# A change to a kernel

A Trainium2 kernel in raw Bass. Each change is traced through the code before it is run; then its result is given, and at the end why.

## The inputs

The reference program's inputs, by name, type and shape:

~~~text
x: float32 [16, 128, 256]
ctx_2048: float32 [16, 128, 256]
mask_BxSxS2_ff0: float32 [16, 128, 128]
g_xattn: float32 [4]
g_ffn: float32 [4]
L0_xattn_Wq: float32 [512, 256]
L0_xattn_Wk: float32 [256, 64]
L0_xattn_Wv: float32 [256, 64]
L0_xattn_Wsk: float32 [256, 64]
L0_xattn_Wsv: float32 [256, 64]
L0_xattn_Wo: float32 [256, 256]
L0_ffn_router_w: float32 [8, 256]
L0_ffn_w1: float32 [8, 256, 128]
L0_ffn_w2: float32 [8, 256, 128]
L0_ffn_w3: float32 [8, 128, 256]
L1_xattn_gamma: float32 []
L1_ffn_gate_w: float32 [8, 256]
L1_ffn_expert_w: float32 [8, 256, 256]
L1_ffn_expert_b: float32 [8, 256]
L2_xattn_wq: float32 [256, 256]
L2_xattn_bq: float32 [256]
L2_xattn_wk: float32 [256, 256]
L2_xattn_bk: float32 [256]
L2_xattn_wv: float32 [256, 256]
L2_xattn_bv: float32 [256]
L2_xattn_wo: float32 [256, 256]
L2_xattn_bo: float32 [256]
L2_ffn_factors: float32 [8, 256, 256]
L2_ffn_bias: float32 [256]
L3_ffn_w12: float32 [8, 256, 256]
L3_ffn_w3: float32 [8, 256, 128]
L3_ffn_router_w: float32 [8, 256]
L3_ffn_expert_bias: float32 [8]
L3_ffn_sw1: float32 [1024, 256]
L3_ffn_sw2: float32 [1024, 256]
L3_ffn_sw3: float32 [256, 1024]
~~~

## The kernel

This version passes the check below. Parts that the changes do not touch are left out, as marked.

~~~python
import numpy as np
from contextlib import ExitStack
import concourse.bass as bass
from concourse import mybir
F32 = mybir.dt.float32
BF16 = mybir.dt.bfloat16
U32 = mybir.dt.uint32
ALU = mybir.AluOpType
ACT = mybir.ActivationFunctionType
AX = mybir.AxisListType
NB = 16
T = 128
C = 256
NC = C // 128
# ... lines 15 to 26 left out
TOP_E = 8
class Flag:
    def __init__(self, sem, per, credit=0, base=0):
        self.sem, self.per, self.credit = sem, per, base + credit
        self.given = credit
    def at(self, item, k):
        return item * self.per + (k + self.credit)
def bass_program(nc, a, out, n_stages=8):
    ctx = ExitStack()
    with ctx:
        def sb(name, shape, dt=F32):
            return ctx.enter_context(nc.sbuf_tensor(name, shape, dt))
        def sem(name):
            return ctx.enter_context(nc.semaphore(name))
        def flag(name, per, credit=0):
            return Flag(sem(name), per, credit)
        psum = ctx.enter_context(nc.psum_tensor("psum", [128, 8 * 512], F32))
        def bank(n, k=1):
            return psum[:, 512 * n:512 * (n + k)]
        x = sb("x", [128, NB, C])
        ident = sb("ident", [128, 128])
        identb = sb("identb", [128, 128], BF16)
        gates = sb("gates", [128, 9])
# ... lines 50 to 52 left out
        x_done = Flag(sem("x_done"), 1)
# ... lines 54 to 58 left out
        xn = sb("xn", [128, 2, 2, C])
# ... lines 60 to 63 left out
        w0x = w_attn[:, 0:768].rearrange("p (c n) -> p c n", c=NC)
        w0c = w_attn[:, 768:1536].rearrange("p (c n) -> p c n", c=NC)
        w0o = w_attn[0:64, 1536:2560].rearrange("p (g n) -> p g n", g=G0)
# ... lines 67 to 70 left out
        q_f = sb("q_f", [128, 2, C])
        kv_f = sb("kv_f", [128, 2, 2, 128])
# ... lines 73 to 81 left out
        PT = sb("PT", [128, 12 * 512])
        rden = sb("rden", [128, 512])
        bc_sb = sb("bc_sb", [128, 512])
# ... lines 85 to 91 stand in the diff
        w3e = arena[:, 6144:10240].rearrange("p (c n) -> p c n", c=NC)
        w7a = arena[:, 0:8192].rearrange("p (e c v m) -> p e c v m", e=16, c=NC, v=2)
        w7b = arena[:, 8192:12288].rearrange("p (e n) -> p e n", e=16)
        wr = sb("wr", [128, 3, NC, TOP_E])
        iota8 = sb("iota8", [128, TOP_E])
# ... lines 97 to 99 left out
        staging = PT[:, 0:4096]
# ... lines 101 to 114 left out
        sil = sb("sil", [128, 2, 2 * T])
        hT = sb("hT", [128, 2, 2 * T])
        qop = ext0[0:96, 0:4096].rearrange("p (s h n) -> p s h n", s=2, h=8)
# ... lines 118 to 124 stand in the diff
        mxr2 = sb("mxr2", [128, 2, 8])
        mxp2 = sb("mxp2", [128, 2, 3, 8], BF16)
        gg = sb("gg", [128, 1])
# ... lines 128 to 143 left out
        qxT = sb("qxT", [128, NC, T], BF16)
        q_tmp = sb("q_tmp", [128, C])
        qpad = sb("qpad", [128, 16, 32])
# ... lines 147 to 160 stand in the diff
        qoT = sb("qoT", [128, NC, T], BF16)
        eb_f = PT[0:96, 0:2048]
        eb_r = PT[0:96, 2048:4096]
        eb_b = PT[0:96, 4096:5120].bitcast(BF16)
        kscr = nc.dram_tensor("kscr", (NB, 3, 128, C), BF16, kind="Internal").ap()
# ... lines 166 to 180 left out
        def give(eng, keys):
            for key in keys:
                fl = f.get(key)
                if fl and fl.given and (key[1], fl.given) not in given:
                    given.add((key[1], fl.given))
                    eng.sem_inc(fl.sem, fl.given)
        LN = [("stats", 1, 0), ("mv", 1, 0), ("veps", 1, 0), ("rstd", 1, 0), ("xn", 1, 0)]
        stage_flags(0, [
# ... lines 189 to 195 stand in the diff
            names = LN + [("xnT_psum", 1, 0), ("xnT", 1, 0), ("y", n, 2 if s in (1, 7) else 0),
                          ("acc", {1: 8, 3: 16, 5: 1, 7: 9}[s], {1: 2, 3: 8, 5: 2, 7: 2}[s])]
# ... lines 198 to 201 left out
            if s in (1, 7):
                names += [("up", n, 0), ("silu", n, 0), ("h", n, 2)]
# ... lines 204 to 212 stand in the diff
                             ("mxT_psum", 1, 0), ("mxT", 1, 0), ("st", 2, 0), ("p", 2, 2), ("pv", 1, 0), ("rden", 1, 0), ("on", 1, 0),
                             ("oquant", 6, 0), ("oT_psum", 1, 0), ("oT", 1, 0), ("y", 1, 0), ("fin", 2, 0)])
# ... lines 215 to 217 left out
        ends[0] = (x_done.sem, NB)
        for s in (1, 3, 5, 7):
            fl = f[s, "acc"]
            ends[s] = (fl.sem, fl.at(NB // 2, 0))
        for n, s in enumerate((2, 4, 6)):
            ends[s] = (x_done.sem, NB * (n + 2))
        block = ctx.enter_context(nc.Block())
        def items(eng, front, back, n=NB, unroll=2):
            front(0, 0, 0)
            with eng.Fori(0, n // unroll - 1) as i:
                for u in range(unroll):
                    back(i * unroll + u, u % 2, lambda v=u: front(i * unroll + (v + 1), (v + 1) % 2, i + (v + 1) // 2))
            for b in range(n - unroll, n):
                nxt = (lambda v=b: front(v + 1, (v + 1) % 2, (v + 1) // 2)) if b + 1 < n else (lambda: None)
                back(b, b % 2, nxt)
        def plain(eng):
            eng.sem_inc(waited, 1)
# ... lines 235 to 244 left out
        def ln_stats(s, dve, b, slot, i4):
            F = lambda n: f[s, n]
            nc.vector.bn_stats(stats[:, i4], x[:, b]).then_inc(F("stats").sem, 1)
            dve.wait_ge(F("stats").sem, F("stats").at(b, 1))
            plain(dve)
            nc.vector.bn_aggr(mv[:, i4], stats[:, i4]).then_inc(F("mv").sem, 1)
# ... lines 251 to 253 left out
            nc.vector.tensor_scalar(out_, x[:, b], mv[:, i4, 0:1], rstd[:, i4], ALU.subtract, ALU.mult).then_inc(F("xn").sem, 1)
        def rstd_step(st, pool):
            F = lambda n: f[st, n]
            def rs(b, s):
                pool.wait_ge(F("mv").sem, F("mv").at(b, 1))
                plain(pool)
                nc.gpsimd.tensor_scalar(veps[:, s], mv[:, s, 1:2], EPS_LN, None, ALU.add).then_inc(F("veps").sem, 1)
                pool.wait_ge(F("veps").sem, F("veps").at(b, 1))
                nc.gpsimd.tensor_tensor(rstd[:, s], veps[:, s], minus_half[:], ALU.pow).then_inc(F("rstd").sem, 1)
            return rs
        def pool_stage(st, pool):
            rs = rstd_step(st, pool)
            step = 4 if st % 2 else 2
            with pool.Fori(0, NB // step) as i:
                for u in range(step):
                    rs(i * step + u, u)
        def split3(V, eng, src, dst, res, fl, item, k0=0):
# ... lines 271 to 273 left out
            eng.wait_ge(fl.sem, fl.at(item, k0 + 1))
            V.tensor_tensor(res, src, dst(0), ALU.subtract).then_inc(fl.sem, 1)
            eng.wait_ge(fl.sem, fl.at(item, k0 + 2))
            if V is nc.gpsimd:
                plain(eng)
# ... lines 279 to 292 stand in the diff
            def wait(n, b, k):
                dve.wait_ge(F(n).sem, F(n).at(b, k))
            def split(b, s):
                P = F("parts")
                qv = q_f[:, s].rearrange("p (h d) -> p h d", d=D0)
# ... lines 298 to 300 left out
                V.tensor_copy(qp(0, 3), qv.unsqueeze(2).to_broadcast([128, H0, 3, D0])).then_inc(P.sem, 1)
# ... lines 302 to 304 left out
                V.tensor_copy(kp(0), kf).then_inc(P.sem, 1)
                V.tensor_copy(kp(1), kf)
                V.tensor_copy(kp(5), kf)
                dve.wait_ge(P.sem, P.at(b, 1))
                V.tensor_tensor(rv, qv, qp(0, 1).rearrange("p h o d -> p h (o d)"), ALU.subtract).then_inc(P.sem, 1)
                dve.wait_ge(P.sem, P.at(b, 2))
                V.tensor_tensor(kr, kf, kp(0), ALU.subtract).then_inc(P.sem, 1)
                dve.wait_ge(P.sem, P.at(b, 3))
                V.tensor_copy(qp(1, 2), rv.unsqueeze(2).to_broadcast([128, H0, 2, D0])).then_inc(P.sem, 1)
                dve.wait_ge(P.sem, P.at(b, 4))
                V.tensor_copy(kp(2), kr)
                V.tensor_copy(kp(3), kr).then_inc(P.sem, 1)
                dve.wait_ge(P.sem, P.at(b, 5))
                V.tensor_tensor(qp(5, 1).rearrange("p h o d -> p h (o d)"), rv, qp(1, 1).rearrange("p h o d -> p h (o d)"), ALU.subtract)
                dve.wait_ge(P.sem, P.at(b, 6))
                V.tensor_tensor(kp(4), kr, kp(3), ALU.subtract).then_inc(P.sem, 1)
# ... lines 321 to 324 left out
                V.tensor_copy(vv[:, 0:2], kvv).then_inc(P.sem, 1)
            def finish(p):
                wait("pv", p, 1)
                V.reciprocal(rden[64:72], bank(3)[64:72]).then_inc(F("rden").sem, 1)
                wait("bc_psum", p, 1)
                V.tensor_copy(bc_sb[0:64], bank(1)[0:64]).then_inc(F("bc").sem, 1)
                wait("bc", p, 1)
                V.tensor_tensor(oT0[:].rearrange("p g (b q) -> p b g q", b=NQB), bank(3)[0:64].rearrange("p (b g q) -> p b g q", b=NQB, g=G0),
                                bc_sb[0:64].rearrange("p (b g q) -> p b g q", b=NQB, g=G0), ALU.mult).then_inc(F("oT").sem, 1)
            def update(p):
                wait("y", p, 1)
                V.scalar_tensor_tensor(x[:, p], bank(2)[:, 0:C], gates[:, 0:1], x[:, p], ALU.mult, ALU.add).then_inc(x_done.sem, 1)
            def first():
# ... lines 338 to 344 stand in the diff
                    w = 2 * KEYS_Q[qb][1]
                    wait("sq", b, k + 1)
                    src = bank(4 + 2 * (k % 2), 2).rearrange("p (e c) -> p e c", e=2)[:, :, 0:m * w].rearrange("p e (j w) -> p e j w", w=w)
                    V.tensor_reduce(mx0[:, qb, j:j + m].rearrange("p j e -> p e j"), src, axis=AX.X, op=ALU.max, negate=True).then_inc(F("mx").sem, 1)
                wait("mx", b, 6)
                split3(V, dve, mx0[:].rearrange("p q j e -> p (q j e)"), lambda r: mxp0[:, r], mxr0[:], F("mparts"), b)
                if n is not None:
                    ln_apply(0, dve, n, 1 - s, xn[:, 1 - s, 0])
                wait("mxT_psum", b, 1)
                V.tensor_copy(mxq0[0:96, :], bank(2).bitcast(BF16)[0:96, 0:128]).then_inc(F("mxT").sem, 1)
# ... lines 355 to 359 left out
            def last(p, s):
                finish(p)
                update(p)
            pipeline(dve, first, body, last)
        def s0_act(act):
            F = lambda n: f[0, n]
            A = nc.scalar
            def wait(n, b, k):
                act.wait_ge(F(n).sem, F(n).at(b, k))
            def copy_xnT(b, s):
                wait("xnT_psum", b, 1)
                A.copy(xnT[:, s, :, 0:T], bank(0)[:, 0:C].rearrange("p (c t) -> p c t", c=NC)).then_inc(F("xnT").sem, 1)
            def copy_qkv(b, s):
                wait("qkv_psum", b, 1)
                A.activation(q_f[:, s], bank(0)[:, 128:384], ACT.Copy, scale=float(D0) ** -0.5).then_inc(F("qkv").sem, 1)
                A.copy(kv_f[:, s], bank(0).rearrange("p (c k) -> p c k", c=4)[:, 0:4:3, :]).then_inc(F("qkv").sem, 1)
# ... lines 376 to 382 stand in the diff
                    wait("qT_psum", b, k + 1)
                    src = bank(1 + (k + 1) % 2).bitcast(BF16).rearrange("p (j g b q) -> p j b g q", j=2, g=G0, b=NQB)
                    A.copy(qT0[:, 2 * k], src[:, 0])
                    A.copy(qT0[:, 2 * k + 1], src[:, 1]).then_inc(F("qkT").sem, 1)
                for k in range(6):
                    wait("st", b, k + 1)
                    A.activation(PT[:, 1024 * k:1024 * (k + 1)], bank(4 + 2 * (k % 2), 2), ACT.Exp).then_inc(F("p").sem, 1)
# ... lines 390 to 395 left out
        def s0_pe(pe):
            F = lambda n: f[0, n]
            MM = nc.tensor.matmul
            def wait(n, b, k):
                pe.wait_ge(F(n).sem, F(n).at(b, k))
            def transpose_xn(b, s):
                wait("xn", b, 1)
# ... lines 403 to 413 left out
            def values(b, s, blocks):
                for qb in blocks:
                    ks = [qb] if qb < 2 else [2 * qb - 2, 2 * qb - 1]
                    wait("p", b, ks[-1] + 1)
                    for hk in range(HK0):
                        for k in ks:
                            t = MM(bank(3)[0:72, 128 * qb:128 * (qb + 1)], v0[:, s, FILLS_T[k][1], 72 * hk:72 * (hk + 1)],
                                   PT[:].rearrange("p (k e j r) -> p k e j r", k=6, e=2, j=4)[:, k, hk % 2, hk // 2],
                                   start=(qb == 0 and hk == 0), stop=(hk == HK0 - 1 and k == ks[-1]), skip_group_check=True)
                if blocks[-1] == NQB - 1:
                    t.then_inc(F("pv").sem, 1)
            def spread(p):
                wait("rden", p, 1)
                MM(bank(1)[0:64], sel0[64:72], rden[64:72], start=True, stop=True).then_inc(F("bc_psum").sem, 1)
# ... lines 428 to 438 left out
            base = [0, 128, 256, 512]
# ... lines 440 to 446 stand in the diff
                kb, qa = bank(1).bitcast(BF16), bank(2).bitcast(BF16)
                pe.wait_ge(P.sem, P.at(b, 7))
# ... lines 449 to 483 left out
                    t.then_inc(F("sq").sem, 1)
# ... lines 485 to 488 left out
                nc.tensor.transpose(bank(2).bitcast(BF16)[0:96, 0:128], mxp0[:].rearrange("p a r -> p (a r)"), identb[:]).then_inc(F("mxT_psum").sem, 1)
# ... lines 490 to 508 left out
                    t.then_inc(F("st").sem, 1)
# ... lines 510 to 517 left out
            def first():
                transpose_xn(0, 0)
                project(0, 0, 0)
            def last(p, s):
                values(p, s, (0, 1, 2, 3))
                spread(p)
                output(p)
# ... lines 525 to 535 left out
            pe.wait_ge(F("xn").sem, F("xn").at(2 * p + 1, 1))
# ... lines 537 to 553 left out
        def bc(ap, shape):
# ... lines 555 to 621 left out
        def glu_pe(st, pe):
            F = lambda n: f[st, n]
            MM = nc.tensor.matmul
            wa, wb, n = (w1a, w1b, 8) if st == 1 else (w7a, w7b, 16)
            def front(p, s, turn):
                ff_front_pe(st, pe, p, s)
# ... lines 628 to 653 left out
        def glu_act(st, act):
            F = lambda n: f[st, n]
            n = 8 if st == 1 else 16
            def front(p, s, turn):
                ff_front_act(st, act, p, s)
            def back(p, s, nxt):
                for j in range(n):
                    if j == 1:
                        router_act(st, act, p)
                    act.wait_ge(F("up").sem, F("up").at(p, j + 1))
                    act.wait_ge(F("h").sem, F("h").at(p, j - 1))
                    nc.scalar.activation(sil[:, j % 2], bank(2 + j % 2)[:, 0:256], ACT.Silu).then_inc(F("silu").sem, 1)
                    if j == n // 2:
                        nxt()
            items(act, front, back, n=NB // 2)
        def glu_dve(st, dve):
# ... lines 670 to 672 left out
            def front(p, s, turn):
                ff_front_dve(st, dve, p, s)
# ... lines 675 to 700 left out
        def s3_pe(pe):
            F = lambda n: f[3, n]
            MM = nc.tensor.matmul
            def front(p, s, turn):
                ff_front_pe(3, pe, p, s)
# ... lines 706 to 718 left out
        def s3_act(act):
            def front(p, s, turn):
                ff_front_act(3, act, p, s)
            def back(p, s, nxt):
                router_act(3, act, p)
                nxt()
            items(act, front, back, n=NB // 2)
        def s3_dve(dve):
            F = lambda n: f[3, n]
            def front(p, s, turn):
                ff_front_dve(3, dve, p, s)
# ... lines 730 to 743 left out
        def s5_pe(pe):
            F = lambda n: f[5, n]
            def front(p, s, turn):
                ff_front_pe(5, pe, p, s)
            def back(p, s, nxt):
                pe.wait_ge(F("xnT").sem, F("xnT").at(p, 1))
                nxt()
                pe.wait_ge(F("acc").sem, F("acc").at(p, -1))
                for u in range(2):
                    for c in range(NC):
                        t = nc.tensor.matmul(bank(2 + s)[:, C * u:C * (u + 1)], xnT[:, s, c, T * u:T * (u + 1)], fsum[:, c], start=(c == 0), stop=(c == NC - 1))
                t.then_inc(F("y").sem, 1)
            items(pe, front, back, n=NB // 2)
        def s5_act(act):
            def front(p, s, turn):
                ff_front_act(5, act, p, s)
            def back(p, s, nxt):
                nxt()
            items(act, front, back, n=NB // 2)
        def s5_dve(dve):
            F = lambda n: f[5, n]
            V = nc.vector
            def front(p, s, turn):
                ff_front_dve(5, dve, p, s)
            def back(p, s, nxt):
                nxt()
                xs = x[:, bass.ds(2 * p, 2)]
                V.tensor_tensor(xs, xs, fb[:].unsqueeze(1).to_broadcast([128, 2, C]), ALU.add).then_inc(F("bias").sem, 1)
                dve.wait_ge(F("bias").sem, F("bias").at(p, 1))
                dve.wait_ge(F("y").sem, F("y").at(p, 1))
                V.scalar_tensor_tensor(xs, bank(2 + s).rearrange("p (u c) -> p u c", u=2), gs5[:], xs, ALU.mult, ALU.add).then_inc(F("acc").sem, 1)
            items(dve, front, back, n=NB // 2)
        POS_Q, POS_K = (0, 1, 0, 1, 0, 2), (0, 0, 1, 1, 2, 0)
        def s2_sp(sp):
            F = lambda n: f[2, n]
# ... lines 779 to 788 stand in the diff
            for u in range(2):
# ... lines 790 to 815 stand in the diff
                                    axis=AX.X, op=ALU.max, negate=True).then_inc(F("mx").sem, 1)
# ... lines 817 to 851 stand in the diff
                    else:
                        wait("mx", b, k - 1)
                    qt, h0 = k // 2, 4 * (k % 2)
# ... lines 855 to 865 stand in the diff
                        wait("mx", b, 3 + k)
                    else:
                        wait("p", b, k - 1)
                    for j in range(2):
                        h = 2 * k + j
                        for lt in range(2):
                            o = bank(4 + 2 * (k % 2) + j)[:, 256 * lt:256 * (lt + 1)]
# ... lines 873 to 894 stand in the diff
            def settle(k):
                dve.wait_ge(fl.sem, fl.at(item, k0 + k))
            V.tensor_reduce(sc[:, 0:1], src, axis=AX.X, op=ALU.max, apply_absolute_value=True).then_inc(fl.sem, 1)
            settle(1)
            V.tensor_scalar(sc[:, 1:2], sc[:, 0:1], 1.0 / 127.0, 1e-8, ALU.mult, ALU.max).then_inc(fl.sem, 1)
            settle(2)
            V.reciprocal(sc[:, 2:3], sc[:, 1:2]).then_inc(fl.sem, 1)
            settle(3)
            V.tensor_scalar(tmp, src, sc[:, 2:3], 127.0, ALU.mult, ALU.min).then_inc(fl.sem, 1)
            settle(4)
            V.tensor_scalar(tmp, tmp, -127.0, MAGIC, ALU.max, ALU.add).then_inc(fl.sem, 1)
# ... lines 906 to 952 left out
                    sp.wait_ge(F("pv").sem, F("pv").at(i * 2 + u, 1))
                    load(i * 2 + (u + 2), u)
        def s4_dve(dve):
            F = lambda n: f[4, n]
            V = nc.vector
            def wait(n, b, k):
                dve.wait_ge(F(n).sem, F(n).at(b, k))
            def front(b, s, turn):
# ... lines 961 to 970 left out
            def back(b, s, nxt):
                for k in range(2):
                    wait("sq", b, k + 1)
                    V.tensor_reduce(mx4[:, 8 * k:8 * k + 8], bank(4 + 2 * k, 2).rearrange("p (h l) -> p h l", h=8), axis=AX.X, op=ALU.max, negate=True).then_inc(F("mx").sem, 1)
# ... lines 975 to 977 left out
                V.tensor_copy(mxq4[0:48, :], bank(3).bitcast(BF16)[0:48, 0:128]).then_inc(F("mxT").sem, 1)
                nxt()
                wait("pv", b, 1)
                pv = bank(3)[:, 0:272].rearrange("p (r d) -> p r d", d=17)
                V.reciprocal(rden[:, 0:16], pv[:, :, 16]).then_inc(F("rden").sem, 1)
                wait("rden", b, 1)
                ov = o_n[:].rearrange("p q h -> p (q h)")
                V.tensor_tensor(ov.rearrange("p (h d) -> p h d", d=16), pv[:, :, 0:16], rden[:, 0:16].unsqueeze(2).to_broadcast([128, 16, 16]), ALU.mult).then_inc(F("on").sem, 1)
# ... lines 986 to 996 left out
        def s4_act(act):
            F = lambda n: f[4, n]
            A = nc.scalar
            def wait(n, b, k):
                act.wait_ge(F(n).sem, F(n).at(b, k))
            def front(b, s, turn):
                wait("xT_psum", b, 1)
                A.copy(qxT[:], bank(0).bitcast(BF16)[:, 0:256].rearrange("p (c t) -> p c t", c=2)).then_inc(F("xT").sem, 1)
                wait("k_psum", b, 1)
                for g in range(4):
                    A.activation(kT4[:, s, g], bank(2)[:, 128 * g:128 * (g + 1)], ACT.Identity, bias=bkc[:, g:g + 1]).then_inc(F("k").sem, 1)
                wait("qT_psum", b, 1)
                A.copy(qT4[:, s], bank(0).rearrange("p (g t) -> p g t", g=4)).then_inc(F("qT").sem, 1)
            def back(b, s, nxt):
                nxt()
                for k in range(2):
                    wait("st", b, k + 1)
                    A.activation(PT[:, 1024 * k:1024 * (k + 1)], bank(4 + 2 * k, 2), ACT.Exp).then_inc(F("p").sem, 1)
                wait("oT_psum", b, 1)
                A.copy(qoT[:], bank(3).bitcast(BF16)[:, 512:768].rearrange("p (c t) -> p c t", c=2)).then_inc(F("oT").sem, 1)
            items(act, front, back)
        def s4_pe(pe):
            F = lambda n: f[4, n]
            MM = nc.tensor.matmul
            def wait(n, b, k):
                pe.wait_ge(F(n).sem, F(n).at(b, k))
            def front(b, s, turn):
# ... lines 1024 to 1043 left out
            def back(b, s, nxt):
# ... lines 1045 to 1053 left out
                    t.then_inc(F("sq").sem, 1)
                wait("mparts", b, 4)
                plain(pe)
                nc.tensor.transpose(bank(3).bitcast(BF16)[0:48, 0:128], mxp4[:].rearrange("p r h -> p (r h)"), identb[:]).then_inc(F("mxT_psum").sem, 1)
# ... lines 1058 to 1067 left out
                    t.then_inc(F("st").sem, 1)
                nxt()
                ptv = PT[:, 0:2048].rearrange("p (r g q) -> p r g q", r=4, g=4)
                pvo = bank(3)[:, 0:272].rearrange("p (h d) -> p h d", d=17)
# ... lines 1072 to 1076 left out
                t.then_inc(F("pv").sem, 1)
# ... lines 1078 to 1098 left out
        def s6_dve(dve):
            F = lambda n: f[6, n]
            def front(b, s, turn):
                ln_stats(6, dve, b, None, s)
                ln_apply(6, dve, b, s, xn[:, s, 0])
            def back(b, s, nxt):
                nxt()
                dve.wait_ge(F("y").sem, F("y").at(b, 1))
                nc.vector.scalar_tensor_tensor(x[:, b], bank(4 + s)[:, 0:C], gates[:, 3:4], x[:, b], ALU.mult, ALU.add).then_inc(x_done.sem, 1)
            items(dve, front, back)
        def s6_act(act):
            F = lambda n: f[6, n]
            def front(b, s, turn):
                act.wait_ge(F("s_psum").sem, F("s_psum").at(b, 1))
                nc.scalar.activation(sgm[:, s], bank(2 + s).rearrange("p (n m) -> p n m", n=2), ACT.Sigmoid, scale=float(T) ** -0.5).then_inc(F("s").sem, 1)
            def back(b, s, nxt):
                nxt()
            items(act, front, back)
        def s6_pe(pe):
            F = lambda n: f[6, n]
            MM = nc.tensor.matmul
            def front(b, s, turn):
                pe.wait_ge(F("xn").sem, F("xn").at(b, 1))
                pe.wait_ge(F(f"ctx_loaded{s}").sem, F(f"ctx_loaded{s}").at(turn, 32))
                for n in range(2):
                    t = MM(bank(2 + s)[:, C * n:C * (n + 1)], xn[:, s, 0, 128 * n:128 * (n + 1)], cnat[:, s], start=True, stop=True)
                t.then_inc(F("s_psum").sem, 1)
            def back(b, s, nxt):
                nxt()
                pe.wait_ge(F("s").sem, F("s").at(b, 1))
                pe.wait_ge(x_done.sem, b + (3 * NB - 1))
                for n in range(2):
                    t = MM(bank(4 + s)[:, 0:C], ctxT[:, s, n], sgm[:, s, n], start=(n == 0), stop=(n == 1))
                t.then_inc(F("y").sem, 1)
# ... lines 1133 to 1136 left out
        def ctx_pipeline(pool, fetch):
            rs = rstd_step(0, pool)
# ... lines 1139 to 1157 left out
        def _(sp):
# ... lines 1159 to 1168 left out
            if n_stages > 3:
                stage_over(sp, 3)
                sp.dma_start(staging[:, 0:1024], a["w4n"]).then_inc(w_loaded[4], 16)
            if n_stages > 4:
# ... lines 1173 to 1177 left out
                sp.dma_start(staging, a["w5"]).then_inc(w_loaded[5], 16)
# ... lines 1179 to 1183 left out
            sp.dma_start(out, x[:]).then_inc(done, 16)
            sp.wait_ge(done, 16)
# ... lines 1186 to 1192 stand in the diff
            for t, name in ((ext0, "ext0"), (mxq0, "mxq0"), (ohq0, "ohq0"), (sel2, "sel2")):
                act.dma_start(t[:], a[name].bitcast(BF16)).then_inc(loaded_c, 16)
# ... lines 1195 to 1198 left out
            act.wait_ge(loaded_c, LOADS_0)
            A = nc.scalar
            A.activation(gates[:, 0:8], gates[:, 0:8], ACT.Tanh).then_inc(gates_ready, 1)
# ... lines 1202 to 1209 left out
        def _(dve):
            V = nc.vector
            dve.wait_ge(loaded_c, LOADS_0)
# ... lines 1213 to 1228 left out
            G = prep_w
# ... lines 1230 to 1237 left out
            V.tensor_tensor(ebias[64:96], eb_r[64:96], eb_b[64:96], ALU.subtract).then_inc(G.sem, 1)
            dve.wait_ge(G.sem, 4)
# ... lines 1240 to 1244 left out
            V.tensor_tensor(gg[:], gates[:, 1:2], gates[:, 8:9], ALU.mult).then_inc(G.sem, 1)
            dve.wait_ge(G.sem, 5)
# ... lines 1247 to 1259 left out
                s4_weights_dve(dve)
                s4_dve(dve)
# ... lines 1262 to 1268 stand in the diff
                s6_dve(dve)
            if n_stages > 7:
# ... lines 1271 to 1273 left out
        def _(pool):
            pool.wait_ge(zero_ready, 1)
            if n_stages > 2:
                def fetch(b, u):
                    pool.dma_start(cnat[:, u], a["ctx"][:, b]).then_inc(c_in[u], 16)
                fetch(0, 0)
                fetch(1, 1)
# ... lines 1281 to 1287 stand in the diff
            pe.wait_ge(prep_w.sem, 5)
            give(pe, [(1, "y")])
            s0_pe(pe)
            for s, prog in enumerate((None, lambda: glu_pe(1, pe), lambda: s2_pe(pe), lambda: s3_pe(pe), lambda: (s4_weights_pe(pe), s4_pe(pe)),
                                      lambda: s5_pe(pe), lambda: s6_pe(pe), lambda: glu_pe(7, pe))):
                if 0 < s < n_stages:
# ... lines 1294 to 1298 left out
                    if s == 5:
                        pe.wait_ge(prep_w.sem, 6)
# ... lines 1301 to 1307 stand in the diff
        return ((u + 0x7FFF + ((u >> 16) & 1)) >> 16).astype(np.uint16)
    def back(bits):
        return (bits.astype(np.uint32) << 16).view(np.float32)
    def chunks(w):
        return np.ascontiguousarray(w.reshape(NC, 128, -1).transpose(1, 0, 2))
# ... lines 1313 to 1322 left out
    sel = np.zeros((128, 64), np.float32)
# ... lines 1324 to 1359 left out
    d["w7"] = np.ascontiguousarray(np.concatenate(units(np.concatenate([w12[:, :, :128], s1]), np.concatenate([w12[:, :, 128:], s2]), down), 1))
    d["wr"] = np.ascontiguousarray(np.stack([chunks(inp[n].T) for n in ("L0_ffn_router_w", "L1_ffn_gate_w", "L3_ffn_router_w")], 1))
    d["iota8"] = np.ascontiguousarray(np.broadcast_to(np.arange(8, dtype=np.float32), (128, 8)))
    d["sbias"] = np.ascontiguousarray(np.broadcast_to(inp["L3_ffn_expert_bias"], (128, 8)))
    eb = np.zeros((96, TOP_E * C), np.float32)
# ... lines 1365 to 1373 stand in the diff
    d["sel2"] = bf16(sel)
    wk = np.zeros((C, 4, 4, 32), np.float32)
    wk[..., :16] = inp["L2_xattn_wk"].T.reshape(C, 4, 4, 16)
    d["wkT"] = np.ascontiguousarray(chunks(wk.reshape(C, -1)).reshape(128, NC, 4, 128))
    bk = np.zeros((4, 4, 32), np.float32)
# ... lines 1379 to 1385 left out
    sel = np.zeros((96, 16, 128), np.float32)
# ... lines 1387 to 1406 left out
~~~

## The check

Each version is built for the chip and then run in the instruction-level simulator with its race detector on. The run must end, and the outputs must be finite and agree with the reference within bounds. A version can fail by a data race, a semaphore race, a deadlock, NaN or inf, wrong values, a read of memory that it has not written, or a refusal by the build. The simulator fills memory that was never written with NaN and refuses most reads of bytes that still belong to an earlier tile.

## Change 1, to the kernel above

~~~diff
--- before.py
+++ after.py
@@ -85,7 +85,8 @@
         sel0 = sb("sel0", [128, 64])
         o_n = sb("o_n", [128, NQB, 64])
         oT0 = sb("oT0", [64, G0, T])
-        arena = sb("arena", [128, 10240 + 3840])
+        arena = sb("arena", [128, 10240 + 3904])
+        tail = arena[:, 10240:]
         v0 = arena[:, 10240:14080].rearrange("p (s c w) -> p s c w", s=2, c=3)
         w1a = arena[:, 0:4096].rearrange("p (e c v m) -> p e c v m", e=TOP_E, c=NC, v=2)
         w1b = arena[:, 4096:6144].rearrange("p (e n) -> p e n", e=TOP_E)
@@ -118,7 +119,12 @@
         kop = q_parts[:].rearrange("p s h r -> p (s h r)")[0:96].rearrange("p (s h n) -> p s h n", s=2, h=8)
         xparts = sb("xparts", [128, 2, 3, C], BF16)
         xres = sb("xres", [128, C])
-        vT2 = sb("vT2", [128, 2, 2, 8, 17])
+        v_raw = sb("v_raw", [128, 2, 2 * 128])
+        v2a = tail[:, 0:1344].rearrange("p (s l w) -> p s l w", s=2, l=2)
+        v2b = tail[:, 1344:3904].rearrange("p (s l w) -> p s l w", s=2, l=2)
+        rd2 = sb("rd2", [68, C])
+        sel2s = sb("sel2s", [68, 128])
+        v2_ready = sem("v2_ready")
         sel2 = sb("sel2", [96, 8, 128], BF16)
         mxq2 = sb("mxq2", [96, C], BF16)
         mx2 = sb("mx2", [128, 2, 8])
@@ -147,14 +153,14 @@
         qT4 = qT0[:].rearrange("p j b g q -> p (j b g q)").bitcast(F32).rearrange("p (s g t) -> p s g t", s=2, g=4)
         kT4 = k_parts[:].rearrange("p s c h r -> p (s c h r)").bitcast(F32).rearrange("p (s g t) -> p s g t", s=2, g=4)
         v4 = sb("v4", [128, 2, 16, 17])
-        mskq = sb("mskq", [128, 2, T])
-        mskT = sb("mskT", [128, 2, T])
+        mskq = q_f[:, 0].rearrange("p (s t) -> p s t", s=2)
+        mskT = q_f[:, 1].rearrange("p (s t) -> p s t", s=2)
         mxq4 = sb("mxq4", [96, 128], BF16)
         mx4 = sb("mx4", [128, 16])
         mxr4 = sb("mxr4", [128, 16])
         mxp4 = sb("mxp4", [128, 3, 16], BF16)
         osc = sb("osc", [128, 4])
-        fsum = sb("fsum", [128, NC, C])
+        fsum = kv_f[:].rearrange("p s c k -> p (s c k)").rearrange("p (c n) -> p c n", c=NC)
         fb = sb("fb", [128, C])
         gs5 = sb("gs5", [128, 1])
         qo = sb("qo", [128, C], BF16)
@@ -189,7 +195,7 @@
             ("ctx_loaded0", 16, 0), ("ctx_loaded1", 16, 0),
             ("stats", 1, 0), ("mv", 1, 0), ("veps", 1, 0), ("rstd", 1, 0), ("xn", 1, 0), ("xnT_psum", 1, 0), ("xnT", 1, 0),
             ("qkv_psum", 1, 0), ("qkv", 2, 0), ("parts", 8, 0), ("kT_psum", 1, 0), ("qT_psum", 2, 0), ("qkT", 3, 0),
-            ("v", 2, 0), ("sq", 6, 0), ("mx", 6, 0), ("mparts", 4, 0), ("mxT_psum", 1, 0), ("mxT", 1, 0),
+            ("sq", 6, 0), ("mx", 6, 0), ("mparts", 4, 0), ("mxT_psum", 1, 0), ("mxT", 1, 0),
             ("st", 6, 0), ("p", 6, 2), ("pv", 1, 0), ("rden", 1, 0), ("bc_psum", 1, 0), ("bc", 1, 0), ("oT", 1, 0), ("y", 1, 0)])
         def ff_flags(s):
             n = {1: 8, 3: 4, 5: 1, 7: 16}[s]
@@ -204,9 +210,9 @@
             stage_flags(s, names, NB // 2)
         ff_flags(1)
         stage_flags(2, LN + [("parts", 5, 0), ("q_stored0", 16, 0), ("q_stored1", 16, 0), ("q_loaded0", 96, 0), ("q_loaded1", 96, 0),
-                             ("k_loaded0", 112, 0), ("k_loaded1", 112, 0),
+                             ("k_loaded0", 96, 0), ("k_loaded1", 96, 0), ("v_loaded0", 16, 0), ("v_loaded1", 16, 0), ("v", 1, 0),
                              ("sq", 4, 0), ("mx", 4, 0), ("mparts", 4, 0), ("mxT_psum", 1, 0), ("mxT", 1, 0), ("st", 4, 0), ("p", 4, 2),
-                             ("pv", 1, 0), ("rden", 1, 0), ("on", 1, 0), ("y", 1, 0)])
+                             ("pv", 1, 0), ("rden", 1, 0), ("bc_psum", 1, 0), ("bc", 1, 0), ("on", 1, 0)])
         ff_flags(3)
         stage_flags(4, LN + [("ctx_loaded0", 48, 0), ("ctx_loaded1", 48, 0), ("quant", 6, 0), ("xT_psum", 1, 0), ("xT", 1, 0), ("q_psum", 1, 0), ("k_psum", 1, 0),
                              ("qdve", 3, 0), ("k", 4, 0), ("qT_psum", 1, 0), ("qT", 1, 0), ("sq", 2, 0), ("mx", 2, 0), ("mparts", 4, 0),
@@ -279,14 +285,17 @@
             V.tensor_copy(dst(1), res).then_inc(fl.sem, 1)
             eng.wait_ge(fl.sem, fl.at(item, k0 + 3))
             V.tensor_tensor(dst(2), res, dst(1), ALU.subtract).then_inc(fl.sem, 1)
-        def pipeline(eng, first, body, last):
+        def pipeline(eng, first, body, last, ahead=1):
             first()
-            body(None, 0, 1, 0, 0)
-            with eng.Fori(0, NB // 2 - 1) as i:
+            body(None, 0, ahead, 0, ahead // 2, 0)
+            loops = (NB - 1 - ahead) // 2
+            with eng.Fori(0, loops) as i:
                 for u in range(2):
-                    body(i * 2 + u, i * 2 + (u + 1), i * 2 + (u + 2), (u + 1) % 2, i + 1)
-            body(NB - 2, NB - 1, None, 1, None)
-            last(NB - 1, 1)
+                    body(i * 2 + u, i * 2 + (u + 1), i * 2 + (u + 1 + ahead), (u + 1) % 2, i + (1 + u + ahead) // 2, i + (1 + u) // 2)
+            for b in range(2 * loops + 1, NB):
+                n = b + ahead if b + ahead < NB else None
+                body(b - 1, b, n, b % 2, n and n // 2, b // 2)
+            last(NB - 1, (NB - 1) % 2)
         def s0_dve(dve):
             F = lambda n: f[0, n]
             V = nc.vector
@@ -338,7 +347,7 @@
                 ln_stats(0, dve, 0, None, 0)
                 ln_apply(0, dve, 0, 0, xn[:, 0, 0])
                 split(0, 0)
-            def body(p, b, n, s, turn):
+            def body(p, b, n, s, turn, turn_b):
                 if n is not None:
                     ln_stats(0, dve, n, None, 1 - s)
                 for k, (qb, j, m) in enumerate(FILLS_Q):
@@ -376,7 +385,7 @@
             def first():
                 copy_xnT(0, 0)
                 copy_qkv(0, 0)
-            def body(p, b, n, s, turn):
+            def body(p, b, n, s, turn, turn_b):
                 wait("kT_psum", b, 1)
                 A.copy(kT0[:], bank(1).bitcast(BF16).rearrange("p (j c t) -> p j c t", j=4, c=2)).then_inc(F("qkT").sem, 1)
                 for k in range(2):
@@ -440,7 +449,7 @@
             def ext(hk, qb, c, k0, n):
                 o = 768 * hk + base[qb] + c * KEYS_T[qb] + k0
                 return ext0[:, o:o + n]
-            def body(p, b, n, s, turn):
+            def body(p, b, n, s, turn, turn_b):
                 if p is not None:
                     values(p, 1 - s, (0, 1))
                 P = F("parts")
@@ -779,10 +788,12 @@
             def load_k(b, s):
                 for r in range(6):
                     sp.dma_start(kop[16 * r:16 * (r + 1), s], kscr[b, POS_K[r]].rearrange("(h d) n -> d h n", d=16)).then_inc(F(f"k_loaded{s}").sem, 16)
-                sp.dma_start(vT2[:, s], a["ctxT17"][:, b]).then_inc(F(f"k_loaded{s}").sem, 16)
-            def q(b, s, turn):
+            def load_v(b, s):
+                sp.dma_start(v_raw[:, s], a["ctxT16"][:, b]).then_inc(F(f"v_loaded{s}").sem, 16)
+            def store_q(b, s, turn):
                 sp.wait_ge(F("parts").sem, F("parts").at(b, 5))
                 sp.dma_start(qscr[s].rearrange("r p n -> p r n"), xparts[:, s]).then_inc(F(f"q_stored{s}").sem, 16)
+            def load_q(b, s, turn):
                 sp.wait_ge(F(f"q_stored{s}").sem, F(f"q_stored{s}").at(turn, 16))
                 for r in range(6):
                     sp.dma_start(qop[16 * r:16 * (r + 1), s], qscr[s, POS_Q[r]].rearrange("(h d) n -> d h n", d=16)).then_inc(F(f"q_loaded{s}").sem, 16)
@@ -790,26 +801,78 @@
                 sp.wait_ge(c_out[u], 16 * (NB // 2))
             for b in range(2):
                 load_k(b, b)
-                q(b, b, 0)
+                load_v(b, b)
+            for b in range(2):
+                store_q(b, b, 0)
+                load_q(b, b, 0)
             with sp.Fori(0, NB // 2 - 1) as i:
                 for u in range(2):
-                    sp.wait_ge(F("pv").sem, F("pv").at(i * 2 + u, 1))
-                    load_k(i * 2 + (u + 2), u)
-                    q(i * 2 + (u + 2), u, i + 1)
+                    b, n = i * 2 + u, i * 2 + (u + 2)
+                    store_q(n, u, i + 1)
+                    sp.wait_ge(F("st").sem, F("st").at(b, 4))
+                    load_k(n, u)
+                    load_q(n, u, i + 1)
+                    sp.wait_ge(F("v").sem, F("v").at(b, 1))
+                    load_v(n, u)
+        def s2_pool(pool):
+            F = lambda n: f[2, n]
+            P = nc.gpsimd
+            rs = rstd_step(2, pool)
+            def lay(b, s, turn, wait=True):
+                pool.wait_ge(F(f"v_loaded{s}").sem, F(f"v_loaded{s}").at(turn, 16))
+                plain(pool)
+                if wait:
+                    pool.wait_ge(F("pv").sem, F("pv").at(b, -1))
+                    plain(pool)
+                raw = v_raw[:, s].rearrange("p (l h d) -> p l h d", l=2, d=16)
+                P.tensor_copy(v2a[:, s].rearrange("p l (h w) -> p l h w", h=4)[:, :, :, 0:16], raw[:, :, 0:4])
+                P.tensor_copy(v2b[:, s, :, 64:640].rearrange("p l (h w) -> p l h w", h=4)[:, :, :, 0:16], raw[:, :, 4:8]).then_inc(F("v").sem, 1)
+            P.memset(tail, 0.0).then_inc(v2_ready, 1)
+            P.memset(rd2[:], 0.0).then_inc(v2_ready, 1)
+            pool.wait_ge(v2_ready, 1)
+            for h in range(4):
+                P.memset(v2a[:, :, :, 64 + 69 * h:65 + 69 * h], 1.0)
+                P.memset(v2b[:, :, :, 129 * h:129 * h + 1], 1.0)
+            rs(0, 0)
+            rs(1, 1)
+            lay(0, 0, 0, False)
+            rs(2, 0)
+            lay(1, 1, 0, False)
+            loops = (NB - 4) // 2
+            with pool.Fori(0, loops) as i:
+                for u in range(2):
+                    rs(i * 2 + (u + 3), (u + 1) % 2)
+                    lay(i * 2 + (u + 2), u, i + 1)
+            b = NB - 3
+            rs(b + 2, (b + 2) % 2)
+            lay(b + 1, (b + 1) % 2, (b + 1) // 2)
+            lay(b + 2, (b + 2) % 2, (b + 2) // 2)
         def s2_dve(dve):
             F = lambda n: f[2, n]
             V = nc.vector
             def wait(n, b, k):
                 dve.wait_ge(F(n).sem, F(n).at(b, k))
-            def front(b, s, turn):
-                ln_stats(2, dve, b, None, s)
+            def operands(b, s):
                 ln_apply(2, dve, b, s, xn[:, s, 0])
                 P = F("parts")
-                dve.wait_ge(F("xn").sem, F("xn").at(b, 1))
+                wait("xn", b, 1)
                 split3(V, dve, xn[:, s, 0], lambda n: xparts[:, s, n], xres[:], P, b)
                 V.tensor_copy(dl[:, 0, 0:1], dl[:, 0, 0:1]).then_inc(P.sem, 1)
-            def back(b, s, nxt):
-                nxt()
+            def finish(p):
+                wait("bc_psum", p, 1)
+                V.reciprocal(bc_sb[:, 0:C], bank(2)[:, 0:C]).then_inc(F("bc").sem, 1)
+                wait("bc", p, 1)
+                V.scalar_tensor_tensor(q_tmp[0:64], bank(3)[0:64, 0:C], gg[0:64], bc_sb[0:64, 0:C], ALU.mult, ALU.mult)
+                V.scalar_tensor_tensor(q_tmp[64:128], bank(3)[64:128, C:2 * C], gg[64:128], bc_sb[64:128, 0:C], ALU.mult, ALU.mult).then_inc(F("on").sem, 1)
+                wait("on", p, 1)
+                V.tensor_tensor(x[:, p], x[:, p], q_tmp[:], ALU.add).then_inc(x_done.sem, 1)
+            def first():
+                for b in range(2):
+                    ln_stats(2, dve, b, None, b)
+                    operands(b, b)
+            def body(p, b, n, s, turn, turn_b):
+                if n is not None:
+                    ln_stats(2, dve, n, None, s)
                 for k in range(4):
                     wait("sq", b, k + 1)
                     V.tensor_reduce(mx2[:, k // 2, 4 * (k % 2):4 * (k % 2) + 4], bank(4 + 2 * (k % 2), 2).rearrange("p (h l) -> p h l", h=4),
@@ -817,35 +880,49 @@
                 wait("mx", b, 4)
                 split3(V, dve, mx2[:], lambda n: mxp2[:, :, n], mxr2[:], F("mparts"), b)
                 wait("mxT_psum", b, 1)
-                V.tensor_copy(mxq2[0:24, :], bank(2).bitcast(BF16)[0:24, 0:256]).then_inc(F("mxT").sem, 1)
-                wait("pv", b, 1)
-                pv = bank(3)[:, 0:272].rearrange("p (r d) -> p r d", d=17)
-                V.reciprocal(rden[:, 0:16], pv[:, :, 16]).then_inc(F("rden").sem, 1)
-                wait("rden", b, 1)
-                V.tensor_tensor(o_n[:].rearrange("p q (h d) -> p (q h) d", d=16), pv[:, :, 0:16], rden[:, 0:16].unsqueeze(2).to_broadcast([128, 16, 16]),
-                                ALU.mult).then_inc(F("on").sem, 1)
-                wait("y", b, 1)
-                V.scalar_tensor_tensor(x[:, b], bank(2)[:, 0:C], gg[:], x[:, b], ALU.mult, ALU.add).then_inc(x_done.sem, 1)
-            items(dve, front, back)
+                V.tensor_copy(mxq2[0:24, :], bank(1).bitcast(BF16)[0:24, 0:256]).then_inc(F("mxT").sem, 1)
+                if p is not None:
+                    finish(p)
+                if n is not None:
+                    operands(n, s)
+            pipeline(dve, first, body, lambda p, s: finish(p), ahead=2)
         def s2_act(act):
             F = lambda n: f[2, n]
-            def front(b, s, turn):
-                pass
-            def back(b, s, nxt):
+            def sums(p):
+                act.wait_ge(F("pv").sem, F("pv").at(p, 1))
+                nc.scalar.copy(rd2[64:68], bank(3)[64:68, 0:C])
+                nc.scalar.copy(rd2[0:4], bank(3)[0:4, C:2 * C]).then_inc(F("rden").sem, 1)
+            def body(p, b, n, s, turn, turn_b):
+                if p is not None:
+                    sums(p)
                 for k in range(4):
                     act.wait_ge(F("st").sem, F("st").at(b, k + 1))
                     nc.scalar.activation(PT[:, 1024 * k:1024 * (k + 1)], bank(4 + 2 * (k % 2), 2), ACT.Exp, scale=0.25).then_inc(F("p").sem, 1)
-            items(act, front, back)
+            pipeline(act, lambda: act.wait_ge(v2_ready, 2), body, lambda p, s: sums(p), ahead=2)
         def s2_pe(pe):
             F = lambda n: f[2, n]
             MM = nc.tensor.matmul
             def wait(n, b, k):
                 pe.wait_ge(F(n).sem, F(n).at(b, k))
-            def front(b, s, turn):
-                pass
-            def back(b, s, nxt, turn):
-                wait(f"q_loaded{s}", turn, 96)
-                wait(f"k_loaded{s}", turn, 112)
+            def values(b, s, heads):
+                ptv = PT[:, 0:4096].rearrange("p (h l q) -> p h l q", h=8, l=2)
+                wait("v", b, 1)
+                if heads[0] == 0:
+                    pe.wait_ge(x_done.sem, b + NB)
+                    plain(pe)
+                for h in heads:
+                    wait("p", b, h // 2 + 1)
+                    for lt in range(2):
+                        g, o = (v2a[:, s, lt, 68 * h:68 * (h + 1)], bank(3)[0:68, 0:C]) if h < 4 else (v2b[:, s, lt, 128 * (h - 4):128 * (h - 3)], bank(3)[:, C:2 * C])
+                        t = MM(o, g, ptv[:, h, lt], start=(h % 4 == 0 and lt == 0), stop=(h % 4 == 3 and lt == 1), skip_group_check=True)
+                if heads[-1] == 7:
+                    t.then_inc(F("pv").sem, 1)
+            def spread(p):
+                wait("rden", p, 1)
+                MM(bank(2)[:, 0:C], sel2s[0:68], rd2[:], start=True, stop=True).then_inc(F("bc_psum").sem, 1)
+            def body(p, b, n, s, turn, turn_b):
+                wait(f"q_loaded{s}", turn_b, 96)
+                wait(f"k_loaded{s}", turn_b, 96)
                 for k in range(4):
                     if k < 2:
                         wait("p", b, k - 1)
@@ -855,11 +932,17 @@
                     for h in range(4):
                         t = MM(bank(4 + 2 * (k % 2), 2)[:, 256 * h:256 * (h + 1)], qop[:, s, h0 + h, 128 * qt:128 * (qt + 1)], kop[:, s, h0 + h], start=True, stop=True)
                     t.then_inc(F("sq").sem, 1)
+                    if p is not None and k == 1:
+                        values(p, 1 - s, range(0, 4))
+                if p is not None:
+                    values(p, 1 - s, range(4, 8))
                 wait("mparts", b, 4)
                 plain(pe)
                 for qt in range(2):
-                    t = nc.tensor.transpose(bank(2).bitcast(BF16)[0:24, 128 * qt:128 * (qt + 1)], mxp2[:, qt].rearrange("p r h -> p (r h)"), identb[:])
+                    t = nc.tensor.transpose(bank(1).bitcast(BF16)[0:24, 128 * qt:128 * (qt + 1)], mxp2[:, qt].rearrange("p r h -> p (r h)"), identb[:])
                 t.then_inc(F("mxT_psum").sem, 1)
+                if p is not None:
+                    spread(p)
                 wait("mxT", b, 1)
                 for k in range(4):
                     if k < 2:
@@ -873,22 +956,10 @@
                             MM(o, sel2[:, h], mxq2[:], start=True, stop=False)
                             t = MM(o, kop[:, s, h, 128 * lt:128 * (lt + 1)], qop[:, s, h], start=False, stop=True)
                     t.then_inc(F("st").sem, 1)
-                ptv = PT[:, 0:4096].rearrange("p (h l q) -> p h l q", h=8, l=2)
-                pvo = bank(3)[:, 0:272].rearrange("p (q h d) -> p q h d", q=2, h=8)
-                for h in range(8):
-                    wait("p", b, h // 2 + 1)
-                    for qt in range(2):
-                        for lt in range(2):
-                            t = MM(pvo[:, qt, h], ptv[:, h, lt, 128 * qt:128 * (qt + 1)], vT2[:, s, lt, h], start=(lt == 0), stop=(lt == 1))
-                t.then_inc(F("pv").sem, 1)
-                wait("on", b, 1)
-                ov = o_n[:].rearrange("p q h -> p (q h)")
-                for qt in range(2):
-                    t = nc.tensor.transpose(bank(2)[:, 128 * qt:128 * (qt + 1)], ov[:, 128 * qt:128 * (qt + 1)], ident[:])
-                t.then_inc(F("y").sem, 1)
-            with pe.Fori(0, NB // 2) as i:
-                for u in range(2):
-                    back(i * 2 + u, u, None, i)
+            def last(p, s):
+                values(p, s, range(8))
+                spread(p)
+            pipeline(pe, lambda: None, body, last, ahead=2)
         MAGIC = 1.5 * 2 ** 23
         def quant(dve, src, dst, sc, tmp, fl, item, k0, amax_done=False):
             V = nc.vector
@@ -1186,7 +1257,7 @@
         @block.scalar
         def _(act):
             n = 0
-            for t, name in ((ident, "ident"), (gates, "gates"), (w0x, "w0x"), (w0c, "w0c"), (w0o, "w0o"), (wr, "wr"), (iota8, "iota8"), (sel0, "sel0"),
+            for t, name in ((ident, "ident"), (gates, "gates"), (w0x, "w0x"), (w0c, "w0c"), (w0o, "w0o"), (wr, "wr"), (iota8, "iota8"), (sel0, "sel0"), (sel2s, "sel2s"),
                             (sbias, "sbias"), (bkc, "bkc"), (fb, "fb")):
                 act.dma_start(t[:], a[name]).then_inc(loaded_c, 16)
             act.dma_start(rows4[:, 0:3], a["rows4"]).then_inc(loaded_c, 16)
@@ -1262,7 +1333,7 @@
             if n_stages > 5:
                 stage_over(dve, 5)
                 dve.wait_ge(w_loaded[5], 16)
-                V.tensor_reduce(fsum[:].rearrange("p c n -> p (c n)"), staging.rearrange("p (r m) -> p m r", r=8), axis=AX.X, op=ALU.add).then_inc(G.sem, 1)
+                V.tensor_reduce(fsum.rearrange("p c n -> p (c n)"), staging.rearrange("p (r m) -> p m r", r=8), axis=AX.X, op=ALU.add).then_inc(G.sem, 1)
                 s5_dve(dve)
             if n_stages > 6:
                 stage_over(dve, 6)
@@ -1281,7 +1352,10 @@
                 ctx_pipeline(pool, fetch)
             for s in range(1 if n_stages > 2 else 0, n_stages):
                 stage_over(pool, s)
-                pool_stage(s, pool)
+                if s == 2:
+                    s2_pool(pool)
+                else:
+                    pool_stage(s, pool)
         @block.tensor
         def _(pe):
             pe.wait_ge(loaded_c, LOADS_0)
@@ -1301,7 +1375,7 @@
                     if s == 7:
                         pe.wait_ge(w_loaded[7], 16)
                     prog()
-LOADS_0 = 16 * (11 + 1 + 4 + 4 + 1)
+LOADS_0 = 16 * (12 + 1 + 4 + 4 + 1)
 def layouts(inp):
     def bf16(v):
         u = np.ascontiguousarray(v, np.float32).view(np.uint32).astype(np.uint64)
@@ -1365,9 +1439,11 @@
     eb[0:96:32] = inp["L1_ffn_expert_b"].reshape(-1)
     d["eb"] = eb
     d["ctx"] = np.ascontiguousarray(inp["ctx_2048"].transpose(1, 0, 2))
-    v = np.ones((128, NB, 2, 8, 17), np.float32)
-    v[..., :16] = inp["ctx_2048"].reshape(NB, 8, 16, 2, 128).transpose(4, 0, 3, 1, 2)
-    d["ctxT17"] = v
+    d["ctxT16"] = np.ascontiguousarray(inp["ctx_2048"].reshape(NB, 8, 16, 2, 128).transpose(4, 0, 3, 1, 2).reshape(128, NB, 256))
+    sel = np.zeros((68, 128), np.float32)
+    sel[0:4, 64:] = np.repeat(np.eye(4), 16, 1)
+    sel[64:, 0:64] = np.repeat(np.eye(4), 16, 1)
+    d["sel2s"] = sel
     sel = np.zeros((96, 8, 128), np.float32)
     for h in range(8):
         sel[h:24:8, h] = 1.0
~~~

### Trace

**Step 1, the hunks in order.**
- `arena` grows by 64 words; `tail` is words 10240 to 14143.
- `vT2` goes. `v_raw`, `v2a`, `v2b`, `rd2`, `sel2s` and `v2_ready` arrive.
- `mskq`/`mskT` alias `q_f`; `fsum` aliases `kv_f`.
- Stage 0 loses flag `v`. Stage 2 gains `v_loaded0/1`, `v`, `bc_psum`, `bc`, loses `y`, and `k_loaded` is 96.
- `pipeline` takes `ahead` and passes `turn_b`; the three stage 0 bodies accept it.
- `s2_sp` splits its loads; `s2_pool` is new.
- Stage 2 DVE, ACT and PE run values one item late. Banks: 1 for mxT, 2 for the spread, 3 for values, 4 to 7 for scores.
- `sel2s` load, `LOADS_0`, `fsum.rearrange`, pool dispatch, host arrays.

**Step 2, space and loads.** Added bytes per partition: 256 + 2048 (`v_raw`) + 1024 (`rd2`) + 512 (`sel2s`) = 3840. Removed: 2176 + 1024 + 1024 + 2048 = 6272. SBUF use falls. The ACT list now holds 12 names, matching `12` in `LOADS_0`. PE waits for `LOADS_0` before anything, which covers `sel2s`.

**Step 3, aliases.** `q_f` and `kv_f` are written in stage 0's `copy_qkv`. `fsum` is written after `stage_over(dve, 5)`. Two of stage 4's three DMAs per slot (`ctx_loaded` 48) appear to fill the masks; their issue lines are left out. `q_f` has no printed use after stage 0. Sizes agree: 256 words per mask, 512 for `fsum`. `w7b` covers `tail` words up to 12288, while `w7a` and `w7b` also cover `w3e`; the w7 load is left out, but a load of the whole must follow stage 3.

**Step 4, `pipeline`.** With `ahead=1`: `loops = 7`, b = 1..14, `turn = i + (2+u)//2 = i+1`, then b = 15 with n None. That is the old sequence. With `ahead=2`: `loops = 6`, b = 1..12, n = 3..14. For u=0, n = 2i+3 has turn i+1 and turn_b i; for u=1, n = 2i+4 has turn i+2 and turn_b i+1. Then b = 13 (n=15), 14, 15. n shares b's slot. Counts close.

**Step 5, value layout.** `v2a` has w = 336; split by 4, pitch 84. Head h's values sit at 84h, and the slice starts at 68h, so they fall at column 16h. The one is at 64+69h, column 64+h. For h=3 the slice is 204..271, with values at 252..267 and the one at 271. `v2b` has w = 640; values sit at 64+144h, column 64+16h of slice 128h, and the one at 129h is column h. No slice contains another head's data, and the rest is zero. Outputs land on partition 16h+d, as `x` needs since queries are loaded with `(h d) n`. Sums are on 64..67 (columns 0:C) and 0..3 (columns C:2C). `sel2s` sends rows 64.. to outputs 0..63 and rows 0..3 to 64..127: correct halves. The host transpose gives (l,h,d), matching `raw`.

**Step 6, accumulation in bank 3.** Could the second `start` spoil the first group? The Trainium skill's PSUM page says `first_mm` clears bits over the bank in the quadrants written, not data. The first group (heads 0..3, M=68) has had its last matmul when h=4 starts. The second group writes other columns. Both sum correctly, and partitions 68..95 of the first half are not read.

**Step 7, reuse of bank 3.** `values(p)` waits `x_done >= p + NB`. For p=1 that is 17, given by `finish(0)`'s final add. `finish(0)` reads bank 3 before `on`, which it waits for. ACT's reads precede `rden`, hence `bc_psum`, hence that add. No reader overlaps PE; ACT and DVE are separated by `rden` and `bc_psum`.

**Step 8, `rd2`.** Rows 4..63 are read by `spread`; who writes them? `P.memset(rd2[:], 0.0)` is the second increment, and ACT waits `v2_ready` 2 before its copies. PE gets there through `rden`. ACT's next overwrite waits `pv(p+1)`, issued by PE after `spread(p)`. Starts 0 and 64 with 4 rows match between source and destination.

**Step 9, Pool.** `memset(tail)` follows `stage_over(pool, 2)`, so `v0` is dead. The ones follow `wait_ge(v2_ready, 1)`. The copies in `lay` come after that wait too, and each waits for its `v_loaded`. Trips: rs 0, 1, lay 0, rs 2, lay 1; loop rs 3..14, lay 2..13; tail rs 15, lay 14, lay 15. All 16 occur once. `lay(2)` waits `pv` for one item, so slot 0 is free. Slots: rs(3) goes to 1, rs(15) to 1.

**Step 10, SP and its buffers.** `store_q(2)` waits `parts(2,5)`, made by DVE body 0 after `sq(0)`, which PE issues after `q_loaded` for item 0. So `qscr[0]` has been read, and `xparts[:,0]` was stored before it was rewritten. `load_k`/`load_q` wait `st(0,4)`, the last use of `kop`/`qop` slot 0. `load_v(2)` waits `v(0)`, after Pool read `v_raw`. Each slot semaphore has one turn in flight; six DMAs give 96.

**Step 11, is there a cycle?** DVE body 0 ends with `operands(2)`, needing rs(2), which Pool reaches after lay(0); `v_loaded0` was loaded in the prologue. DVE body 1 needs rs(3), which precedes lay(2), after lay(1). lay(2) needs `pv(0)` from PE body 1, which needs x_done 16, `v(0)` and the exps of item 0. PE's `spread(0)` needs ACT `sums(0)`, first in ACT body 1 and needing only `pv(0)`. DVE's `finish(0)` follows the mxT copy, and PE issues transpose, spread, then waits mxT. PE body 2's `values(1)` needs x_done 17, given in DVE body 1. Last trip: `values(15)` needs lay(15), which needs `pv` for 14 items and `load_v(15)`, issued after `v(13)`. No cycle.

**Step 12, PT and banks 4 to 7.** Exp(b, k) waits `st(b, k+1)`, issued after both halves of `values(p)`; matmuls complete in order, so PT is read first. `sq` k=0 waits `p` through item b-1's k=2, the last reader of bank 4/5; k=1 waits k=3. Bank 1's transpose waits `mparts(b)`, after DVE's previous copy.

**Step 13, DVE operands.** Each `scalar_tensor_tensor` has one PSUM input, with starts 0 or 64 matching. `q_tmp` and `bc_sb` are rewritten only after `bc_psum(p+1)`, which follows x_done. Slot n's `mv` and `rstd` are rewritten after `xn` of item b was waited for.

**Step 14, flags.** If a semaphore is shared by name with a base, stage 0's unused `v` had to go, and it did. `stage_flags` and any hidden stage 0 use of `v` are left out. `rden` moves to ACT in stage 2, bounded by stage ends.

**Step 15, weighing.** No printed line gives a fault. The riskiest new access is `values(p)` rewriting bank 3 while `finish(p-1)` could still read it, closed by `pe.wait_ge(x_done.sem, b + NB)`. Remaining doubt lies in the hidden mask loads and other uses of `q_f` and `kv_f`. The forecast is that the run ends with matching values.

Verdict before the run: it passes the check (chance of passing: 82 in 100).

### Result

The version passed the check.

## Why change 1 passed

A near version failed with a data race:

~~~text
PsumBankConflict: PSUM bank conflict (core 0): PE WRITE(psum) and the earlier DVE READ(psum) both use PSUM bank 3, partitions 0-31, and nothing orders them: the earlier instruction is DVE instruction #924 and engine PE is only synchronized with DVE instructions through #922.
[cut]
~~~

From that version to this one:

~~~diff
--- before.py
+++ after.py
@@ -908,4 +908,7 @@
                 ptv = PT[:, 0:4096].rearrange("p (h l q) -> p h l q", h=8, l=2)
                 wait("v", b, 1)
+                if heads[0] == 0:
+                    pe.wait_ge(x_done.sem, b + NB)
+                    plain(pe)
                 for h in heads:
                     wait("p", b, h // 2 + 1)
~~~

The easiest place to break is bank 3. `finish(p-1)` reads it in the two `scalar_tensor_tensor` lines. In DVE's body it comes after the `mxT` copy, and PE's next body soon issues `values(p)`, which writes bank 3 again.

Without the added lines, `values(p)` waits only for `v`, whose `pv` wait (from item 2 on) shows earlier matmuls done, and for `p`, which is ACT's work. The `mxT` wait covers DVE only up to the copy before `finish(p-1)`.

The near version's message says this: PE writes bank 3, partitions 0-31, unordered with DVE read #924, while PE is synchronized only through #922. Likely #924 is the first `scalar_tensor_tensor` (it reads `bank(3)[0:64, 0:C]`) and #922 the `mxT` copy.

The line `pe.wait_ge(x_done.sem, b + NB)` closes the gap. Stage 0 leaves `x_done` at 16 and each `finish` adds 1. So `values(1)` waits for 17, given by `finish(0)`'s last add, which follows the wait on `on` and both reads. `values(0)` needs only 16. No cycle arises: `finish(0)` needs `spread(0)`, in the PE body before `values(1)`.

The deciding rule, in the message and on the PSUM page of the Trainium skill, is that two engines' accesses to one bank and quadrant must be ordered.

The trace in hindsight. The forecast was right. Steps 7 and 15 decided it: they name the reuse of bank 3 against `finish(p-1)` and close it with the `x_done` wait, with 17 for item 1, which recounts correctly. Step 11 shows that the same wait makes no cycle.



Steps 3 and 14 rested on left-out lines: the stage 4 mask loads, the w7 load, other uses of `q_f` and `kv_f`, and `stage_flags`. The pass settles for the simulator that the aliases and the removed stage 0 flag `v` do no harm there. Chip behaviour was not run.

To carry over. When a software pipeline delays one engine's reading of a PSUM bank by an item, find the wait that puts the next write of that bank after the last delayed read; a wait on an earlier step of the reading engine's body does not cover it.
